# A change to a kernel

A Trainium2 kernel in Tile. Each change is traced through the code before it is run; then its result is given, and at the end why.

## The inputs

From the reference program:

~~~python
kernel_name = 'mk_decoder_preln_d1_seqx_r4_23ee3c'
~~~

The reference program's inputs, by name, type and shape:

~~~text
x: float32 [4, 512, 512]
ctx_512: float32 [4, 512, 128]
L0_attn_weight_qkv: float32 [3072, 512]
L0_attn_weight_proj: float32 [512, 2048]
L0_ffn_gate_w: float32 [8, 512]
L0_ffn_w1: float32 [8, 352, 512]
L0_ffn_w2: float32 [8, 352, 512]
L0_ffn_w3: float32 [8, 512, 352]
L0_ffn_sw1: float32 [704, 512]
L0_ffn_sw2: float32 [704, 512]
L0_ffn_sw3: float32 [512, 704]
~~~

## The kernel

This version passes the check below. Parts that the changes do not touch are left out, as marked.

~~~python
from contextlib import ExitStack
import concourse.bass as bass
import concourse.tile as tile
from concourse import mybir
from concourse.masks import make_causal_mask, make_identity
from concourse._compat import with_exitstack
F32 = mybir.dt.float32
BF16 = mybir.dt.bfloat16
AF = mybir.ActivationFunctionType
ALU = mybir.AluOpType
AX = mybir.AxisListType
PSUM = bass.MemoryType.PSUM
P = 128
B, S, HID = 4, 512, 512
NT = S // P
NC = HID // P
NKV, QPG, D = 4, 4, 128
XKV, XG, XD = 8, 4, 16
E, I = 8, 352
IS = 2 * I
NI = -(-IS // P)
TT = B * NT
NTILE = 36
# ... lines 24 to 30 left out
def decoder_kernel(
# ... lines 32 to 37 left out
    gateT: bass.AP,
# ... lines 39 to 45 left out
):
    nc = tc.nc
    const = ctx.enter_context(tc.tile_pool(name="const", bufs=1))
    xpool = ctx.enter_context(tc.tile_pool(name="xpool", bufs=1))
    small = ctx.enter_context(tc.tile_pool(name="small", bufs=4))
    ident = const.tile([P, P], F32, tag="ident", name="ident")
    make_identity(nc, ident)
    masks = const.tile([P, NT, P], F32, tag="masks", name="masks")
    make_causal_mask(nc, masks[:, 0, :], mask_val=MASK)
    ones16 = const.tile([P, P], BF16, tag="ones16", name="ones16")
    nc.gpsimd.memset(ones16, 1.0)
    tri16 = const.tile([P, P], BF16, tag="tri16", name="tri16")
    nc.gpsimd.affine_select(
        out=tri16,
        in_=ones16,
        compare_op=ALU.is_gt,
        fill=0.0,
# ... lines 63 to 76 stand in the diff
        back,
        pattern=[[1, TT]],
        base=-TT,
        channel_multiplier=0,
        allow_small_or_imprecise_dtypes=True,
    )
    rowsum = const.tile([P, TT], I32, tag="rowsum", name="rowsum")
    nc.gpsimd.iota(rowsum, pattern=[[0, B], [P // NT, NT]], base=0, channel_multiplier=1)
    rownum = const.tile([P, TT], F32, tag="rownum", name="rownum")
    mults = const.tile([P, TT], F32, tag="mults", name="mults")
    nc.gpsimd.iota(
        mults,
        pattern=[[P, TT]],
        base=0,
        channel_multiplier=0,
        allow_small_or_imprecise_dtypes=True,
    )
    tileno = const.tile([P, NTILE], F32, tag="tileno", name="tileno")
    nc.gpsimd.iota(
        tileno,
        pattern=[[1, NTILE]],
        base=0,
        channel_multiplier=0,
        allow_small_or_imprecise_dtypes=True,
    )
    mhalf = const.tile([P, NT], F32, tag="mhalf", name="mhalf")
    nc.gpsimd.memset(mhalf, -0.5)
    before = const.tile([P, E, E], F32, tag="before", name="before")
    nc.gpsimd.memset(before, 1.0)
    nc.gpsimd.affine_select(
# ... lines 107 to 109 left out
        fill=0.0,
        base=0,
        pattern=[[1, E], [-1, E]],
        channel_multiplier=0,
# ... lines 114 to 128 left out
    fixed = Ordered(nc.vector, True)
    xb = [xpool.tile([P, NT, HID], F32, tag=f"x{b}", name=f"x{b}") for b in range(B)]
    def norm_parts(b, dst, vector, gpsimd, engine):
        mv = small.tile([P, NT, 2], F32, tag="mv", name=f"mv{b}")
        def moments(s):
            st = small.tile([P, 6], F32, tag="st", name=f"st{b}_{s}")
            vector.bn_stats(st, xb[b][:, s, :])
            vector.bn_aggr(mv[:, s, :], st)
        rstd = small.tile([P, NT], F32, tag="rstd", name=f"rstd{b}")
        def scale():
            vector.tensor_scalar(rstd, mv[:, :, 1], EPS, None, ALU.add)
            gpsimd.tensor_tensor(rstd, rstd, mhalf, ALU.pow)
        def apply(s):
            engine.tensor_scalar(
                dst(s),
                xb[b][:, s, :],
                mv[:, s, 0:1],
                rstd[:, s : s + 1],
                ALU.subtract,
                ALU.mult,
            )
        return (
            [lambda s=s: moments(s) for s in range(NT)]
            + [scale]
            + [lambda s=s: apply(s) for s in range(NT)]
        )
    QSCALE = float(1.0 / D**0.5)
    Q = 32
    CELL = [0, 4, 7, 9]
# ... lines 158 to 172 stand in the diff
            "04 14 24 34 31 11 01 21 01 21 31 12 02 32 22 12 31 01 21 32 "
            "23 03 13 34 23 13 03 02 32 13 24 01 32 02 12 31 21 03 23 13 "
            "34 03 23 13 32 02 12 23 34 02 12 21 03 33 14 24 01 31"
        ).split()
    ]
    fpool = ctx.enter_context(tc.tile_pool(name="ffn", bufs=1))
    dram = ctx.enter_context(tc.tile_pool(name="dram", bufs=1, space=bass.MemoryType.DRAM))
    normed = dram.tile([B * S + 1, HID], F32, tag="normed", name="normed")
    late_pj = ctx.enter_context(ExitStack())
    pj = late_pj.enter_context(tc.tile_pool(name="proj", bufs=1, side="right"))
    late_wp = ctx.enter_context(ExitStack())
    wp = late_wp.enter_context(tc.tile_pool(name="wattn", bufs=1))
    NB = 4
    cqTs, ckTs, vpad, ctxs = [], [], [], []
    cxn = cxnT = ctxT = rows0 = rows1 = None
    def heads(t):
# ... lines 189 to 191 left out
    def five(tag, name, parts=(1,) * 5):
        t = wp.tile([P, 5 * S], F32, tag=tag, name=name)
        ends = [S * sum(parts[:k]) for k in range(len(parts) + 1)]
        return [t[:, i:j] for i, j in zip(ends, ends[1:])]
    def load_context(b, t):
        ctxs.append(t.rearrange("p (s d) -> p s d", s=NT))
        sync.dma_start(ctxs[b], cx[b].rearrange("(s p) d -> p s d", p=P))
    def turn_context(b, t):
        for s in range(NT):
            tensor.transpose(quarter(t, s), ctxs[b][:, s, :], ident)
        scalar.copy(ctxT, t)
    def turn_tokens(s, xn, t):
        for c in range(NC):
            tensor.transpose(quarter(t, c), xn[:, c * P : (c + 1) * P], ident)
        scalar.copy(
            cxnT[:, :, s * P : (s + 1) * P], t.rearrange("p (c d) -> p c d", c=NC)
# ... lines 208 to 224 left out
    with ExitStack() as ph:
        p2 = ph.enter_context(tc.tile_pool(name="a2", bufs=2))
        ps = ph.enter_context(tc.tile_pool(name="aps", bufs=2, space=PSUM))
        for s in range(NT):
            for p, r, n in lay(s):
                queue = nc.scalar if p else nc.sync
                queue.dma_start(xb[0][p : p + n, s, :], x[0, s * P + r : s * P + r + n])
        wqkv_v = wqkvT.rearrange("(c p) (g w) -> p c g w", p=P, g=NKV)
        wv = wp.tile([P, NC, NKV, D], F32, tag="wv", name="wv")
        wqk, wpr = [], []
        for g in range(NKV):
            t = wp.tile([P, NC, (QPG + 1) * D], F32, tag=f"wqk{g}", name=f"wqk{g}")
            for cols in [slice(h * D, (h + 1) * D) for h in (QPG, 0, 1, 2, 3)] if g == 0 else [
                slice(0, (QPG + 1) * D)
            ]:
                nc.sync.dma_start(t[:, :, cols], wqkv_v[:, :, g, cols])
            wqk.append(t)
            if g == 0:
                for c in range(NC):
                    nc.sync.dma_start(wv[:, c], wqkv_v[:, c, :, (QPG + 1) * D :])
            t = pj.tile([P, QPG, HID], F32, tag=f"wpr{g}", name=f"wpr{g}")
            nc.sync.dma_start(
                t,
                wprojT[g * QPG * D : (g + 1) * QPG * D].rearrange(
                    "(h p) d -> p h d", p=P
# ... lines 250 to 260 stand in the diff
            xns[b] = []
            def inputs(s):
                xns[b].append(p2.tile([P, HID], F32, tag="xn", name=f"{name}_{s}"))
                return xns[b][s]
            return norm_parts(b % B, inputs, fixed, nc.gpsimd, fixed)
        def norm_first():
            xns[0], parts = [], []
            def moments(s):
                st = small.tile([P, 6], F32, tag="st", name=f"fst{s}")
                mv = small.tile([P, 2], F32, tag="fmv", name=f"fmv{s}")
                rstd = small.tile([P, 1], F32, tag="frstd", name=f"frstd{s}")
                vector.bn_stats(st, xb[0][:, s, :])
                vector.bn_aggr(mv, st)
                vector.tensor_scalar(rstd, mv[:, 1:2], EPS, None, ALU.add)
                nc.gpsimd.tensor_tensor(rstd, rstd, mhalf[:, 0:1], ALU.pow)
                parts.append((mv, rstd))
            def apply(s):
                mv, rstd = parts[s]
                xn = p2.tile([P, HID], F32, tag="xn", name=f"xn0_{s}")
                vector.tensor_scalar(
                    xn, xb[0][:, s, :], mv[:, 0:1], rstd, ALU.subtract, ALU.mult
                )
                xns[0].append(xn)
# ... lines 284 to 289 left out
        def turn(b, s):
            if s == 0:
                xnTs[b] = p2.tile([P, NC, S], F32, tag="xnT", name=f"xnT{b}", bufs=1)
            t = ps.tile([P, NC, P], F32, tag="mm", name=f"xt{b}_{s}")
            for c in range(NC):
                tensor.transpose(t[:, c, :], xns[b][s][:, c * P : (c + 1) * P], ident)
            nc.scalar.copy(xnTs[b][:, :, s * P : (s + 1) * P], t)
        def product(name, operands, done):
            held = []
            def job(k, lhsT, rhs):
                if k == 0:
                    held.append(ps.tile([P, S], F32, tag="mm", name=name))
                tensor.matmul(
                    held[0], lhsT=lhsT, rhs=rhs, start=k == 0, stop=k == len(operands) - 1
                )
                if k == len(operands) - 1:
                    done(held[0])
            return [
                lambda k=k, o=o: job(k, *(o() if callable(o) else o))
                for k, o in enumerate(operands)
            ]
        def values(b):
            jobs = []
            vs[b] = dram.tile([NKV, Q, S // Q, D], F32, tag=f"vs{b}", name=f"vs{b}")
            for s in range(NT):
                def done(t, s=s):
                    v = p2.tile([P, HID], F32, tag="xn", name=f"v{b}_{s}")
                    nc.scalar.copy(v, t)
                    for k in range(P // Q):
                        nc.sync.dma_start(
                            vs[b][:, :, s * (P // Q) + k, :].rearrange("g r d -> r g d"),
                            v[k * Q : (k + 1) * Q].rearrange("r (g d) -> r g d", g=NKV),
                        )
                jobs += product(
                    f"pv{b}_{s}",
                    [
# ... lines 326 to 329 left out
                        for c in range(NC)
# ... lines 331 to 333 left out
            return jobs
        def spread(b, g):
            v4 = p2.tile([P, S // Q, D], F32, tag="v4", name=f"v4_{b}_{g}", bufs=1)
# ... lines 337 to 339 left out
        def project(b, g, h):
            def done(t):
                if h == QPG:
                    kT = p2.tile([P, S], F32, tag="kT", name=f"kT{b}_{g}")
                    nc.scalar.copy(kT, t)
                    kTs[b, g] = kT
                else:
                    qT = p2.tile([P, S], F32, tag="qT", name=f"qT{b}_{g}_{h}", bufs=3)
                    nc.scalar.mul(qT, t, QSCALE)
                    qTs[b, g, h] = qT
            return product(
                f"pq{b}_{g}_{h}",
                [(wqk[g][:, c, h * D : (h + 1) * D], xnTs[b][:, c, :]) for c in range(NC)],
                done,
            )
        def output(b, g):
            jobs = []
            for s in range(NT if b < B - 1 else 1):
                xs = xb[b][:, s, :]
                jobs += product(
                    f"pj{b}_{g}_{s}",
# ... lines 361 to 364 left out
                    lambda t, xs=xs: nc.vector.tensor_tensor(xs, t, xs, ALU.add),
                )
            return jobs
        def scores(u):
            b, g, h = u
            qT, kT = qTs.pop(u), kTs[b, g]
            pr = [
                p2.tile(
# ... lines 373 to 375 left out
                    name=f"pr{b}_{g}_{h}_{i}",
# ... lines 377 to 380 left out
            nmx = small.tile([P, NT], F32, tag="nmx", name=f"nmx{b}_{g}_{h}")
            sm = small.tile([P, NT], F32, tag="sm", name=f"sm{b}_{g}_{h}")
            def part(i):
                n = (i + 1) * P
                sc = ps.tile([P, S], F32, tag="sc", name=f"sc{b}_{g}_{h}_{i}")
                tensor.matmul(
                    sc[:, :n], lhsT=qT[:, i * P : n], rhs=kT[:, :n], start=True, stop=True
                )
                fixed.tensor_tensor(
                    sc[:, i * P : n], sc[:, i * P : n], masks[:, i, :], ALU.add
                )
                fixed.tensor_reduce(
                    nmx[:, i : i + 1], sc[:, :n], AX.X, ALU.max, negate=True
                )
                nc.scalar.activation(
                    pr[i],
                    sc[:, :n],
                    AF.Exp,
                    bias=nmx[:, i : i + 1],
                    accum_out=sm[:, i : i + 1],
                )
            def divide():
                rs = small.tile([P, NT], F32, tag="rs", name=f"rs{b}_{g}_{h}")
                fixed.reciprocal(rs, sm)
                for i in range(NT):
                    fixed.tensor_scalar(pr[i], pr[i], rs[:, i : i + 1], None, ALU.mult)
            def turn_blocks():
                if h == 0:
                    turned[b, g] = p2.tile(
                        [P, QPG, 10, P], F32, tag="prT", name=f"prT{b}_{g}", bufs=1
                    )
                to = turned[b, g][:, h]
                for i in range(NT):
                    for j in range(0, i + 1, 2):
# ... lines 415 to 417 left out
                        fixed.transpose(
# ... lines 419 to 421 left out
            return [lambda i=i: part(i) for i in range(NT)], divide, turn_blocks
        def bank_of(a, name):
            return ps.tile([P, QPG, NT, Q], F32, tag=f"po{a}", name=name, bufs=1)
        def attend(b, g):
            w, v4 = turned.pop((b, g)), v4s.pop((b, g))
            po = [bank_of(a, f"po{b}_{g}_{a}") for a in range(P // Q)]
            left = {}
            for a in range(P // Q):
                for n in range(S // Q):
                    j, k = divmod(n, P // Q)
                    i = j if (k + j) % NT <= (a + j) % NT else j + 1
                    if i < NT:
                        left.setdefault((a, NT - i), []).append((n, i))
            open_, todo = set(), [sum(1 for a, _ in SIDE if a == q) for q in range(P // Q)]
            for a, count in SIDE:
                n, i = left[a, count].pop(0)
                j, k = divmod(n, P // Q)
                rows = slice(a * Q, (a + 1) * Q)
                cell = CELL[j] + i - j
                todo[a] -= 1
                tensor.matmul(
                    po[a][:, :, i:, :],
                    lhsT=v4[rows, n, :],
                    rhs=w[rows, :, cell : cell + count, k * Q : (k + 1) * Q],
                    start=a not in open_,
                    stop=todo[a] == 0,
                )
                open_.add(a)
            assert not any(left.values())
# ... lines 451 to 463 stand in the diff
            for _ in range(count):
                tensor.transpose(idle[:, 0:P], ident, ident)
        for s, count in enumerate((20, 8, 9, 4)):
            keep_busy(count)
            turn(0, s)
            if s + 2 < NT:
                pinned = True
                apply(s + 2)
                pinned = False
# ... lines 473 to 478 stand in the diff
            if s < 0:
                turn_context(0, t)
            else:
                turn_tokens(s, xns[B][s], t)
        def claim_queries():
            nonlocal cqTs
            *cqTs, t = five("wqk0", "cq")
            load_context(0, t)
        def claim_keys():
            nonlocal ckTs, ctxT
            *ckTs, ctxT = five("wqk1", "ck")
        def claim_values():
            nonlocal rows0, rows1
            *some, t = five("wqk2", "cv", (2, 2, 1))
            vpad.extend(v.rearrange("p (s k d) -> p s k d", s=NT, k=XKV) for v in some)
            rows0, rows1 = t[0:XG], t[32 : 32 + XG]
            nc.gpsimd.memset(rows0, 0.0)
            nc.gpsimd.memset(rows1, 1.0)
            nc.sync.dma_start(normed[B * S : B * S + 1], rows0[0:1, :])
        def claim_tokens():
            nonlocal cxnT
            cxnT = wp.tile([P, NC, S], F32, tag="wv", name="cxnT")
# ... lines 501 to 522 left out
        for _ in range(2):
# ... lines 524 to 528 left out
        def quota(b, g, h):
            if b == 0:
                return ((5, 5, 4, 0) if g == 0 else (3, 5, 5, 3))[h]
            if b < B - 1 or g == 0:
                return ((3, 7, 6, 4) if g == 0 else (3, 6, 6, 4))[h]
            return NT if n == len(units) - 1 else LAST[h] + (n > len(units) - 6)
        for n, u in enumerate(units):
# ... lines 536 to 538 left out
            if b > 0 and (g, h) == (0, 0):
                begun = len(waiting) % NC
                waiting[begun:begun] = values(b)
                owed = begun + NT * NC
            if b == B - 1 and g * QPG + h > 10:
# ... lines 544 to 548 left out
            elif g + 1 < NKV:
                ahead = project(b, g + 1, QPG) + project(b, g + 1, 0)
            elif b + 1 < B:
# ... lines 552 to 554 left out
            if whole:
                left = len(waiting) % NC
                count = left + (NC if left < 2 else 0) + 2
# ... lines 558 to 561 left out
            def fill(*lists):
                for jobs in lists:
                    if jobs:
                        jobs.pop(0)()
                        return
            for k in range(NT):
                between[k]()
                if turns:
                    turns.pop(0)()
                    if whole and k == 1:
                        norms.pop(0)()
                        norms.pop(0)()
                if k == 1:
                    for job in later:
                        job()
                if k == 0 and early_turn:
                    fill(some, ahead)
# ... lines 579 to 584 stand in the diff
                ahead = project(b + 1, 0, QPG) + project(b + 1, 0, 0)
                while len(some) > 2:
                    fill(some)
            elif h == QPG - 1 and len(ahead) >= NC:
                for _ in range(max(1, len(some) - 2)):
                    fill(some)
            if h == 0 and n > 0:
                while ahead:
                    fill(ahead)
                fill(some)
                b_, g_, _ = units[n - 1]
                attend(b_, g_)
                waiting += output(b_, g_)
                if g > 0:
                    spread(b, g)
            while ahead or some:
                fill(ahead, some)
            if (g, h) == (0, 2):
                spread(b, 0)
            if b == B - 1:
                for job in early.get((g, h), []):
                    job()
        for job in later + waiting:
            job()
        prepare(0)
        attend(B - 1, NKV - 1)
# ... lines 611 to 617 stand in the diff
        nonlocal sh, sw12, swl, sw3, hT
        sh = late_sh.enter_context(tc.tile_pool(name="shared", bufs=1, side="right"))
        sw12 = sh.tile([P, NC, 2, IS - HALF], F32, tag="sw12", name="sw12")
        swl = sh.tile([P, NC, 2, HALF], F32, tag="swl", name="swl")
        sw3 = sh.tile([P, NI, HID], F32, tag="sw3", name="sw3")
        hT = [sh.tile([P, S], F32, tag=f"hT{j}", name=f"shT{j}") for j in range(NI)]
        w12 = [w.rearrange("(c p) i -> p c i", p=P) for w in (sw1T, sw2T)]
        moves = []
        for j in range(NI - 1):
            cols = slice(j * P, (j + 1) * P)
            moves += [(sw12[:, :, k, cols], w12[k][:, :, cols]) for k in range(2)]
        moves += [(swl[:, :, k, :], w12[k][:, :, IS - HALF :]) for k in range(2)]
        moves += [(sw3[:, j, :], sw3T[j * P : (j + 1) * P]) for j in range(NI - 1)]
        moves.append((sw3[HALF:, NI - 1, :], sw3T[IS - HALF :]))
        return [lambda to=to, of=of: sync.dma_start(to, of) for to, of in moves]
    sh = sw12 = swl = sw3 = hT = None
    fnTs = {}
    soon = []
    def group(jobs, bank, name, operands, done):
        held = []
        for k, (lhsT, rhs) in enumerate(operands):
            def job(k=k, lhsT=lhsT, rhs=rhs):
                if k == 0:
                    held.append(bank(name))
                tensor.matmul(
                    held[0], lhsT=lhsT, rhs=rhs, start=k == 0, stop=k == len(operands) - 1
                )
                if k == len(operands) - 1:
                    done(held[0])
            jobs.append(job)
    def add_to(b, s, store=False):
        def add(t):
            xs = xb[b][:, s, :]
            vector.tensor_tensor(xs, t, xs, ALU.add)
# ... lines 652 to 654 left out
        return add
    def shared_jobs(b, bank):
        jobs = []
        fn = fnTs[b]
        for j in range(NI - 1):
            sl = []
            def gate_(t, j=j, sl=sl):
                sl.append(sh.tile([P, S], F32, tag="sl", name=f"sl{b}_{j}", bufs=2))
                scalar.activation(sl[0], t, AF.Tanh, scale=0.5)
                vector.scalar_tensor_tensor(sl[0], sl[0], 1.0, t, ALU.add, ALU.mult)
            def mul(t, j=j, sl=sl):
                vector.scalar_tensor_tensor(hT[j], t, 0.5, sl[0], ALU.mult, ALU.mult)
            for k, done in enumerate((gate_, mul)):
                group(
                    jobs,
                    bank,
                    f"sh{b}_{j}_{k}",
                    [
                        (sw12[:, c, k, j * P : (j + 1) * P], fn[:, c, :])
                        for c in range(NC)
# ... lines 675 to 677 left out
        def both(t):
            sl = sh.tile([P, S], F32, tag="sl", name=f"sl{b}_l", bufs=2)
            scalar.activation(sl[:HALF], t[:HALF], AF.Tanh, scale=0.5)
            vector.scalar_tensor_tensor(
                sl[HALF:], sl[:HALF], 1.0, t[:HALF], ALU.add, ALU.mult
            )
            soon.append(
# ... lines 685 to 688 left out
        group(
            jobs,
            bank,
            f"sh{b}_l",
            [(swl[:, c].rearrange("p k i -> p (k i)"), fn[:, c, :]) for c in range(NC)],
            both,
        )
        for s in range(NT):
            cols = slice(s * P, (s + 1) * P)
            group(
                jobs,
                bank,
                f"sy{b}_{s}",
                [(hT[j][:, cols], sw3[:, j, :]) for j in range(NI - 1)]
                + [(hT[NI - 1][HALF:, cols], sw3[HALF:, NI - 1, :])],
                add_to(b, s, True),
            )
        return jobs
    with ExitStack() as ph:
        p1 = ph.enter_context(tc.tile_pool(name="c1", bufs=1))
        p2 = ph.enter_context(tc.tile_pool(name="c2", bufs=2))
        ps = ph.enter_context(tc.tile_pool(name="cps", bufs=1, space=PSUM))
        NU = B * XKV
        xn, *more = five("wqk3", "cxn", (4, 1))
        xn = xn.rearrange("p (s d) -> p s d", s=NT)
        for b in range(2, B):
# ... lines 715 to 721 stand in the diff
            parts = norm_parts(b, lambda s: xn[:, s, :], vector, gpsimd, gpsimd)
            apply = parts[NT + 1 :]
            parts[NT + 1 :] = [lambda: [job() for job in apply]]
            return parts + [lambda: pad_values(b)], [
                lambda: turn_context(b, single(f"tc{b}"))
            ] + [
                lambda s=s: turn_tokens(s, xn[:, s, :], single(f"tx{b}_{s}"))
                for s in range(NT)
            ]
        nmxs = {}
        def row_maxima(n, step, mm, tag="s1"):
            q, k = cqTs[n % NB], ckTs[n % NB]
            s, gp = divmod(step, 2)
            if step == 0:
                nmxs[n] = p2.tile([P, NT, XG], F32, tag="nmx", name=f"cnmx{n}")
            scs = [
                ps.tile([P, S], F32, tag=tag, name=f"s1_{n}_{step}_{i}", bufs=3)
                for i in range(2)
            ]
            for i in range(2):
                r = 32 * (2 * gp + i)
                mm.append(
# ... lines 744 to 758 left out
        def shift(n):
            t = single(f"tm{n}")
            tensor.transpose(
                t[: NT * XG, 0:P], nmxs.pop(n).rearrange("p s h -> p (s h)"), ident
# ... lines 763 to 770 left out
        def weights(n, step, mm, tag="s2"):
            q, k = cqTs[n % NB], ckTs[n % NB]
            t, gp = step // 2, 1 - step % 2
            scs = [
                ps.tile([P, S], F32, tag=tag, name=f"s2_{n}_{step}_{i}", bufs=3)
                for i in range(2)
            ]
            ws = [
                p2.tile([P, S], F32, tag="w", name=f"w{n}_{step}_{i}", bufs=10)
                for i in range(2)
            ]
            for i in range(2):
                r = 32 * (2 * gp + i)
                mm.append(
# ... lines 785 to 796 left out
        def gather(n, po, ws, t):
            b, kv = divmod(n, XKV)
            for h in range(XG):
                tensor.matmul(
                    po[32 * h : 32 * (h + 1), :],
# ... lines 802 to 806 left out
        def take(n, po):
            oT = p2.tile([P, S], F32, tag="oT", name=f"coT{n}")
            scalar.copy(oT, po)
            return oT
        def add_heads(n, oT):
            b, kv = divmod(n, XKV)
            t = single(f"to{n}")
            for s in range(NT):
                tensor.transpose(quarter(t, s), oT[:, s * P : (s + 1) * P], ident)
# ... lines 816 to 825 left out
            xs = xb[b][:, :, kv * 64 : (kv + 1) * 64]
            gpsimd.tensor_tensor(xs, xs, o.rearrange("p s g d -> p s (g d)"), ALU.add)
        def route(b):
            parts = norm_parts(
                b, lambda s: xn[:, s, :], vector, gpsimd, vector if b == B - 1 else gpsimd
            )
            apply = parts[NT + 1 :]
            parts[NT + 1 :] = [lambda: [job() for job in apply]]
            def tokens(s):
                if s == 0:
                    fnTs[b] = sh.tile([P, NC, S], F32, tag="fnT", name=f"fnT{b}")
                t = single(f"tf{b}_{s}")
                for c in range(NC):
                    tensor.transpose(quarter(t, c), xn[:, s, c * P : (c + 1) * P], ident)
                scalar.copy(
                    fnTs[b][:, :, s * P : (s + 1) * P],
                    t.rearrange("p (c d) -> p c d", c=NC),
                )
                if s == NT - 1:
                    for i in range(NT):
                        for p, r, n in lay(i):
                            at = b * S + i * P + r
                            sync.dma_start(normed[at : at + n], xn[p : p + n, i, :])
# ... lines 849 to 869 stand in the diff
            pb = p1.tile([P, NT, E], F32, tag="pb", name=f"pb{b}", bufs=2)
            gt = p1.tile(full, F32, tag="gt", name=f"gt{b}")
            ge = p1.tile(full, F32, tag="ge", name=f"ge{b}")
            mine = pb.unsqueeze(3).to_broadcast(full)
            theirs = pb.unsqueeze(2).to_broadcast(full)
            these = slice(b * NT, (b + 1) * NT)
            def exp():
                vector.tensor_reduce(mx, lg, AX.X, ALU.max)
                vector.tensor_tensor(
                    pb, lg, mx.unsqueeze(2).to_broadcast([P, NT, E]), ALU.subtract
                )
                scalar.activation(pb, pb, AF.Exp)
            def divide():
                vector.tensor_reduce(mx, pb, AX.X, ALU.add)
                vector.reciprocal(mx, mx)
                vector.tensor_tensor(
# ... lines 886 to 891 left out
            def count():
# ... lines 893 to 896 left out
                vector.tensor_reduce(ranks[:, these, :], gt, AX.X, ALU.add)
# ... lines 898 to 901 left out
        spare = ["fill", "s2", "s2", "s2"]
        def bank(name):
            tag = "fill" if busy else spare[0]
            spare.append(spare.pop(0))
            return ps.tile([P, S], F32, tag=tag, name=name, bufs=3 if tag == "s2" else 1)
        jobs, fill, po, last, oT = [], [], None, None, None
        for s in range(NT):
            group(
                fill,
                bank,
                f"pl{s}",
                [
                    (last_outs[g][h][:, s * P : (s + 1) * P], wpr[g][:, h, :])
                    for g in range(0 if s > 0 else NKV - 1, NKV)
                    for h in range(QPG)
                ],
                add_to(B - 1, s),
            )
        def run(some, count):
            for job in some[:count]:
                if job is not None:
                    job()
            del some[:count]
# ... lines 925 to 927 left out
        def catch_up():
            run(soon, len(soon))
# ... lines 930 to 932 left out
        for i in range(0, LAG, 2):
# ... lines 934 to 936 left out
            run(mm, 4)
            run(after, 2)
            run(fill, 2)
# ... lines 940 to 943 left out
        for i in range(LAG, NU * 8):
# ... lines 945 to 947 left out
            if i == SWAP:
                run(fill, len(fill))
# ... lines 950 to 960 left out
            if whole:
                run(fill, -(-2 * len(fill) // (SWAP - i)) if i < SWAP else 2)
# ... lines 963 to 969 left out
            if b < B - 1:
                if u == XKV - 3 and step == 0:
                    moments, turn = enter(b + 1)
                if u >= XKV - 3 and moments:
                    run(moments, 1)
                if whole and (u == XKV - 2 and step > 3 or u == XKV - 1):
                    run(turn, 1 if u == XKV - 2 or step == 0 else 2)
            if mstep == 0:
                nextpo = ps.tile([P, S], F32, tag="po", name=f"cpo{m}")
            if whole:
                held = ws
            else:
                po = nextpo
                last = (m, po, ws + held, mstep // 2)
            if oT is not None and mstep == 4:
                add_heads(*oT)
                if oT[0] % XKV == XKV - 1:
                    b = oT[0] // XKV
                    parts, tokens = route(b)
                    jobs += [None] + parts + [None] * (2 if b > 0 else 1)
                    for job in tokens:
                        jobs += [(job,)] + [None] * (b > 0)
                    def more(b=b):
                        fill.extend(logits(b, bank, lambda lg: jobs.extend(choose(b, lg))))
                        fill.extend(shared_jobs(b, bank))
                    jobs.append(more)
                oT = None
            if jobs and not isinstance(jobs[0], tuple):
                run(jobs, 1)
            elif jobs and whole:
                jobs.pop(0)[0]()
            if i > SWAP:
                run(loads, 1)
        for i in range(NU * 8 - LAG, NU * 8, 2):
# ... lines 1004 to 1006 left out
            run(mm, 4)
            run(list(exps), 2)
            catch_up()
            run(fill, 2)
            if i == NU * 8 - LAG:
                shift(NU - 1)
            oT = finish(last) or oT
            if mstep == 0:
                po = ps.tile([P, S], F32, tag="po", name=f"cpo{m}")
            last = (m, po, ws[1] + ws[0], mstep // 2)
            if mstep == 2:
                add_heads(*oT)
                oT = None
            run(jobs, 2)
        run(fill, 4)
        oT = finish(last)
        busy = False
        run(fill, 4)
        add_heads(*oT)
# ... lines 1026 to 1032 stand in the diff
        parts = logits(B - 1, single, lambda lg: chosen.extend(choose(B - 1, lg)))
# ... lines 1034 to 1043 stand in the diff
    late_wp.close()
    wall = ctx.enter_context(tc.tile_pool(name="wall", bufs=1))
    w1all = wall.tile([P, E, NC, I], F32, tag="w1all", name="w1all")
    w2all = wall.tile([P, E, NC, I], F32, tag="w2all", name="w2all")
    slots, gains = [], []
    with ExitStack() as ph:
# ... lines 1050 to 1057 stand in the diff
            nc.tensor.matmul(
                pos[:, d:, :],
                lhsT=ones16,
                rhs=sel[:, : TT - d, :],
                start=False,
                stop=d == TT - 1,
            )
        tot = ps.tile([P, E], F32, tag="tot", name="tot")
        for d in range(TT):
            nc.tensor.matmul(
                tot, lhsT=ones16, rhs=sel[:, d, :], start=d == 0, stop=d == TT - 1
            )
        full = p2.tile([P, E, TT], F32, tag="full", name="full")
        nc.vector.scalar_tensor_tensor(
            full,
            tot.unsqueeze(2).to_broadcast([P, E, TT]),
            float(-P // 2),
            mults.unsqueeze(1).to_broadcast([P, E, TT]),
            ALU.add,
# ... lines 1077 to 1079 left out
        nc.vector.tensor_reduce(ntile, full, AX.X, ALU.add)
# ... lines 1081 to 1085 left out
        nc.vector.tensor_reduce(first, ahead, AX.X, ALU.add)
        end = p2.tile([P, E], F32, tag="end", name="end")
        nc.vector.tensor_tensor(end, first, ntile, ALU.add)
# ... lines 1089 to 1096 left out
        nc.vector.tensor_reduce(nth, ahead, AX.X, ALU.add)
        shift = p2.tile([P, E], F32, tag="shift", name="shift")
        nc.vector.tensor_scalar(
            shift, end, float(-P), float(NTILE * P - P // 2), ALU.mult, ALU.add
        )
        nc.vector.scalar_tensor_tensor(shift, nth, float(-P // 2), shift, ALU.mult, ALU.add)
        nc.vector.scalar_tensor_tensor(half, nth, 1.0, half, ALU.add, ALU.mult)
# ... lines 1104 to 1116 left out
        nc.vector.tensor_reduce(its, ahead, AX.X, ALU.add)
# ... lines 1118 to 1125 left out
        nc.vector.tensor_reduce(whose, past, AX.X, ALU.add)
        owner = fpool.tile([P, SINGLE], I32, tag="owner", name="owner")
        nc.vector.tensor_scalar(owner, whose[:, :SINGLE], float(E - 1), None, ALU.min)
        nc.vector.scalar_tensor_tensor(
# ... lines 1130 to 1133 left out
            ALU.add,
            ALU.min,
        )
        owners = fpool.tile([P, E], I32, tag="owners", name="owners")
        nc.vector.tensor_scalar(owners, its, float(E - 1), None, ALU.min)
        rare = fpool.tile([P, 1], I32, tag="rare", name="rare")
        nc.vector.tensor_tensor(rare, its[:, 0:1], its[:, 1:2], ALU.min)
        nc.vector.tensor_scalar(first, first, float(P), None, ALU.mult)
        slot = p2.tile([P, TT, E], F32, tag="slot", name="slot")
        nc.vector.tensor_tensor(
            slot, pos, first.unsqueeze(1).to_broadcast([P, TT, E]), ALU.add
# ... lines 1145 to 1152 left out
        nc.vector.tensor_tensor(slot, slot, over, ALU.add)
        for k in range(2):
# ... lines 1155 to 1158 left out
            at = p2.tile([P, TT], F32, tag="at", name=f"at{k}")
            nc.vector.tensor_reduce(at, mine, AX.X, ALU.add)
            t = fpool.tile([P, TT], I32, tag=f"slots{k}", name=f"slots{k}")
            nc.vector.tensor_copy(t, at)
            slots.append(t)
# ... lines 1164 to 1166 left out
            t = fpool.tile([P, TT], F32, tag=f"gains{k}", name=f"gains{k}")
            nc.vector.tensor_reduce(t, mine, AX.X, ALU.add)
            gains.append(t)
# ... lines 1170 to 1173 left out
        parts = []
        for op, value in ((ALU.bitwise_and, P - 1), (ALU.arith_shift_right, 7)):
# ... lines 1176 to 1179 left out
            parts.append(f)
        place, tile_ = parts
        pick = ps.tile([P, 5, NTILE], F32, tag="pick", name="pick")
        for k in range(2):
# ... lines 1184 to 1193 left out
            nc.vector.tensor_tensor(
                at_place,
                column.unsqueeze(1).to_broadcast([P, TT, P]),
# ... lines 1197 to 1199 left out
            nc.vector.tensor_tensor(
                nums[:, :, 0],
                in_tile,
                rownum.unsqueeze(2).to_broadcast([P, TT, NTILE]),
# ... lines 1204 to 1212 left out
            for i in range(3):
                g = p2.tile([P, TT], BF16, tag=f"g{i}", name=f"g{k}_{i}")
# ... lines 1215 to 1221 left out
                if i < 2:
                    left = p2.tile([P, TT], F32, tag=f"left{i}", name=f"left{k}_{i}")
# ... lines 1224 to 1234 left out
        nc.vector.tensor_scalar(own, pick[:, 0], float(B * S), None, ALU.add)
        picked = fpool.tile([P, NTILE], I32, tag="picked", name="picked")
        nc.vector.scalar_tensor_tensor(picked, pick[:, 1], float(P), own, ALU.mult, ALU.add)
        by_half = []
        for k in range(2):
            t = fpool.tile([P, PAIRS], I32, tag=f"half{k}", name=f"half{k}")
            nc.vector.tensor_copy(t, picked[:, SINGLE:])
            nc.vector.memset(t[(1 - k) * P // 2 : (2 - k) * P // 2], B * S)
            by_half.append(t)
        gain = fpool.tile([P, NTILE], F32, tag="gain", name="gain")
        nc.vector.tensor_copy(gain, pick[:, 2])
        nc.vector.tensor_tensor(gain, pick[:, 3], gain, ALU.add)
        nc.vector.tensor_tensor(gain, pick[:, 4], gain, ALU.add)
# ... lines 1248 to 1250 left out
            nc.sync.dma_start(w1all[:, e], w1T[e].rearrange("(c p) i -> p c i", p=P))
            nc.sync.dma_start(w2all[:, e], w2T[e].rearrange("(c p) i -> p c i", p=P))
        xgs, xTs = {}, {}
        def gather_rows(t):
            xg = rx.tile([P, HID], F32, tag="xg", name=f"xg{t}", bufs=4)
            nc.gpsimd.indirect_dma_start(
                out=xg,
                out_offset=None,
                in_=normed,
                in_offset=bass.IndirectOffsetOnAxis(ap=picked[:, t : t + 1], axis=0),
            )
            xgs[t] = xg
        def turn_rows(t, ps, bufs=2):
            xT = rx.tile([P, NC, P], F32, tag="xT", name=f"xT{t}")
            bank = ps.tile([P, NC, P], F32, tag="t", name=f"xt{t}", bufs=bufs)
            for c in range(NC):
# ... lines 1267 to 1276 stand in the diff
            gather_rows(t)
        for t in range(2):
            turn_rows(t, ps, 1)
        for job in jobs[-12:]:
            job()
    late_sh.close()
    rows = out.rearrange("b s d -> (b s) d")
    with ExitStack() as ph:
        wl = ph.enter_context(tc.tile_pool(name="wall3", bufs=1, side="right"))
        p2 = ph.enter_context(tc.tile_pool(name="r2", bufs=2))
        ps = ph.enter_context(tc.tile_pool(name="rps", bufs=2, space=PSUM))
        w3all = wl.tile([P, E, len(IC), HID], F32, tag="w3all", name="w3all")
        for e in range(E):
            nc.sync.dma_start(
                w3all[:, e, 0:2, :], w3T[e, 0:256].rearrange("(c p) d -> p c d", p=P)
            )
# ... lines 1293 to 1299 left out
        def copy_second(t):
            k = 2 * (t - SINGLE) + 1
            e = number_of(owners[0:1, k : k + 1], mybir.EngineType.DVE)
            for w, to in (
                (w1all, xb[0][:, :, 0:I]),
                (w2all, xb[1][:, :, 0:I]),
                (w3all, xb[2][:, 0 : len(IC), :]),
# ... lines 1307 to 1329 left out
        def project(t, e, w, tag):
            h = ps.tile([P, I], F32, tag=tag, name=f"{tag}_{t}")
            for c in range(NC):
                for some, of in parts_of(t, e, w):
                    tensor.matmul(
# ... lines 1335 to 1338 left out
                        stop=c == NC - 1,
                    )
            return h
        def turn_hidden(t, hm):
            ht = ps.tile([P, len(IC), P], F32, tag="ht", name=f"ht{t}", bufs=1)
            for ic, (i0, m) in enumerate(IC):
                tensor.transpose(ht[:m, ic, :], hm[:, i0 : i0 + m], ident)
# ... lines 1346 to 1349 left out
        def leave(t, e, hT):
            y = ps.tile([P, HID], F32, tag="y", name=f"y{t}", bufs=1)
            parts = parts_of(t, e, w3all)
            for ic, (_, m) in enumerate(IC):
                for some, of in parts:
# ... lines 1355 to 1367 left out
            ):
                nc.gpsimd.indirect_dma_start(
# ... lines 1370 to 1373 left out
                    bounds_check=B * S - 1,
                    oob_is_err=False,
                    compute_op=ALU.add,
                )
        BEHIND = 4
        _, (w,) = nc.values_load_multi_w_load_instructions(
# ... lines 1380 to 1396 left out
        for n, t in enumerate(order):
# ... lines 1398 to 1408 left out
            if 1 < n + 1 < len(order):
                turn_rows(order[n + 1], ps)
# ... lines 1411 to 1413 left out
            late.append((t, e, hm))
# ... lines 1415 to 1420 left out
        with tc.If(w < E):
            t = SINGLE
            gather_rows(t)
            turn_rows(t, ps)
# ... lines 1425 to 1445 left out
):
# ... lines 1447 to 1449 left out
    laid = {
# ... lines 1451 to 1454 left out
        "gateT": np.swapaxes(L0_ffn_gate_w, 0, 1),
# ... lines 1456 to 1464 left out
    for name, a in laid.items():
        a = np.ascontiguousarray(a)
        arrays[f"in_{name}"] = a
        args.append(
            nc.dram_tensor(
# ... lines 1470 to 1472 left out
    args.append(nc.dram_tensor("out_0", (B, S, HID), F32, kind="ExternalOutput").ap())
# ... lines 1474 to 1477 left out
~~~

## The check

Each version is built for the chip and then run in the instruction-level simulator with its race detector on. The run must end, and the outputs must be finite and agree with the reference within bounds. A version can fail by a data race, a semaphore race, a deadlock, NaN or inf, wrong values, a read of memory that it has not written, or a refusal by the build. The simulator fills memory that was never written with NaN and refuses most reads of bytes that still belong to an earlier tile. Tile gives a tile its slot at its first write; tiles of one tag take their slots in the order in which the code first writes them, while other ready work may be reordered; a deadlock over slots is found when the kernel is built. The race detector takes semaphore waits and drains, with what follows from them, as order. Queue order serves between TensorE's matmuls and transposes, except in the row-tile case below; on another engine it does not order a compute instruction's write after an earlier compute instruction's read, whatever the distance. It also counts as data races, when nothing orders them, two engines on one PSUM bank and 32-partition quadrant, reads included; two matmuls from different row tiles of one tiling mode into one bank and quadrant; and two Pool instructions in which different Q7 cores both read or both write the same 16 partitions, the cores being counted from each operand's start partition. A wait on an engine's compute instruction covers its earlier compute instructions. Most reads of SBUF or PSUM bytes last written under another tensor's name are refused, padding included.

## Change 1, to the kernel above

~~~diff
--- before.py
+++ after.py
@@ -63,14 +63,6 @@
         base=0,
         pattern=[[1, P]],
         channel_multiplier=-1,
-    )
-    column = const.tile([P, P], F32, tag="column", name="column")
-    nc.gpsimd.iota(
-        column,
-        pattern=[[1, P]],
-        base=0,
-        channel_multiplier=0,
-        allow_small_or_imprecise_dtypes=True,
     )
     back = const.tile([P, TT], F32, tag="back", name="back")
     nc.gpsimd.iota(
@@ -158,15 +150,16 @@
     def lay(s):
         r = Q * s
         return [(0, r, P - r)] + ([(P - r, 0, r)] if r else [])
-    def masks_and_rows():
+    def more_masks():
         for s in range(1, NT):
             n = P - Q * s
             nc.gpsimd.tensor_copy(masks[:, s, :], masks[:, 0, :])
             nc.gpsimd.memset(masks[:n, s, n:], 0.0)
             for p in range(n, P, Q):
                 nc.gpsimd.memset(masks[p : p + Q, s, :n], MASK)
-        nc.vector.tensor_scalar(rowsum, rowsum, P - 1, None, ALU.bitwise_and)
-        nc.vector.tensor_copy(rownum, rowsum)
+    def rows_of_tiles():
+        fixed.tensor_scalar(rowsum, rowsum, P - 1, None, ALU.bitwise_and)
+        fixed.tensor_copy(rownum, rowsum)
     SIDE = [
         tuple(int(c) for c in w)
         for w in (
@@ -250,11 +243,11 @@
                 ),
             )
             wpr.append(t)
-            if g + 1 < B:
+            for b in {1: (1,), NKV - 1: range(2, B)}.get(g, ()):
                 for s in range(NT):
                     for p, r, n in lay(s):
                         nc.sync.dma_start(
-                            xb[g + 1][p : p + n, s, :], x[g + 1, s * P + r : s * P + r + n]
+                            xb[b][p : p + n, s, :], x[b, s * P + r : s * P + r + n]
                         )
         xns, xnTs, vs, v4s, kTs, qTs, turned, outs = {}, {}, {}, {}, {}, {}, {}, {}
         def norm(b, name):
@@ -451,13 +444,15 @@
             o = pj.tile([P, QPG, S], F32, tag="oT", name=f"oT{b}_{g}", bufs=NKV)
             by_block = o.rearrange("p h (i a r) -> p a h i r", i=NT, r=Q)
             for a in range(P // Q):
-                nc.scalar.copy(by_block[:, a], po[a])
+                if a % 2 and (b, g) == (B - 1, NKV - 1):
+                    fixed.tensor_copy(by_block[:, a], po[a])
+                else:
+                    nc.scalar.copy(by_block[:, a], po[a])
             outs[b, g] = [o[:, h] for h in range(QPG)]
         units = [(b, g, h) for b in range(B) for g in range(NKV) for h in range(QPG)]
         pinned = True
         apply = norm_first()
         pinned = False
-        masks_and_rows()
         idle = ps.tile([P, S], F32, tag="sc", name="idle")
         bank_of(0, "unused")
         def keep_busy(count):
@@ -473,6 +468,7 @@
         keep_busy(5)
         for job in project(0, 0, QPG) + project(0, 0, 0):
             job()
+        more_masks()
         waiting, ahead, norms = values(0), [], []
         def enter_tile(s):
             t = ps.tile([P, S], F32, tag="mm", name=f"tx0_{s}")
@@ -579,6 +575,8 @@
                 elif not whole:
                     fill(ahead, some)
             later = [divide, turn_blocks]
+            if n == 0:
+                rows_of_tiles()
             if len(norms) > 2 or norms and b == B - 1 and g * QPG + h > 12:
                 norms.pop(0)()
             if whole:
@@ -611,7 +609,9 @@
         last_outs = [outs[B - 1, g] for g in range(NKV)]
     probs = fpool.tile([P, TT, E], F32, tag="probs", name="probs")
     ranks = fpool.tile([P, TT, E], F32, tag="ranks", name="ranks")
-    gate = fpool.tile([P, NC, E], F32, tag="gate", name="gate")
+    COL = P // NC
+    gate = fpool.tile([P, NC, COL], F32, tag="gate", name="gate")
+    stack = fpool.tile([P, E], F32, tag="stack", name="stack")
     HALF = P // 2
     late_sh = ctx.enter_context(ExitStack())
     def open_shared():
@@ -715,7 +715,13 @@
             more.append(p1.tile([P, S], F32, tag=f"ctx{b}", name=f"ctx{b}"))
         for b in range(1, B):
             load_context(b, more[b - 1])
-        sync.dma_start(gate, gateT.rearrange("(c p) e -> p c e", p=P))
+        gpsimd.memset(gate, 0.0)
+        sync.dma_start(gate[:, :, 0:E], gateT.rearrange("(c p) e -> p c e", p=P))
+        gpsimd.tensor_copy(stack, ident[:, 0:E])
+        for c in range(1, NC):
+            gpsimd.tensor_tensor(
+                stack, stack, ident[:, c * COL : c * COL + E], ALU.add
+            )
         def single(name):
             return ps.tile([P, S], F32, tag="s1", name=name, bufs=3)
         def enter(b):
@@ -849,21 +855,30 @@
             return parts, [lambda s=s: tokens(s) for s in range(NT)]
         def logits(b, bank, then):
             held = []
-            def part(s):
-                if s == 0:
-                    t = bank(f"lg{b}")[:, 0 : NT * E]
-                    held.append(t.rearrange("p (s e) -> p s e", e=E))
+            def chunks():
+                t = bank(f"lc{b}")
                 for c in range(NC):
                     tensor.matmul(
-                        held[0][:, s, :],
-                        lhsT=fnTs[b][:, c, s * P : (s + 1) * P],
-                        rhs=gate[:, c, :],
-                        start=c == 0,
-                        stop=c == NC - 1,
+                        t[c * COL : (c + 1) * COL, :],
+                        lhsT=gate[:, c, :],
+                        rhs=fnTs[b][:, c, :],
+                        start=True,
+                        stop=True,
                     )
-                if s == NT - 1:
-                    then(held[0])
-            return [lambda s=s: part(s) for s in range(NT)]
+                held.append(p1.tile([P, S], F32, tag="lc", name=f"lcs{b}"))
+                scalar.copy(held[0], t)
+            def sums():
+                t = bank(f"lg{b}")[:, 0 : NT * E].rearrange("p (s e) -> p s e", e=E)
+                for s in range(NT):
+                    tensor.matmul(
+                        t[:, s, :],
+                        lhsT=held[0][:, s * P : (s + 1) * P],
+                        rhs=stack,
+                        start=True,
+                        stop=True,
+                    )
+                then(t)
+            return [chunks, lambda: None, sums, lambda: None]
         def choose(b, lg):
             full = [P, NT, E, E]
             mx = small.tile([P, NT], F32, tag="gmx", name=f"gmx{b}")
@@ -1026,7 +1041,7 @@
         run(jobs, len(jobs))
         parts, tokens = route(B - 1)
         run(parts, len(parts))
-        while len(fill) > 24:
+        while len(fill) > 20:
             run(fill, 1)
             catch_up()
         chosen = []
@@ -1034,10 +1049,10 @@
         for s in range(NT):
             tokens[s]()
             run(fill, 3)
-            if s > 0:
-                parts[s - 1]()
-                run(fill, 2)
-        parts[NT - 1]()
+        chunks, _, sums, _ = parts
+        chunks()
+        run(fill, 4)
+        sums()
         run(chosen, len(chosen))
         run(fill, len(fill))
         pinned = pinned_mm = False
@@ -1050,8 +1065,22 @@
         ps = ph.enter_context(tc.tile_pool(name="dps", bufs=1, space=PSUM))
         pd = ph.enter_context(ExitStack())
         p2 = pd.enter_context(tc.tile_pool(name="d2", bufs=1))
+        jobs = shared_jobs(
+            B - 1, lambda name: ps.tile([P, S], F32, tag="fill", name=name, bufs=4)
+        )
+        EARLY = 2 * NC
+        for job in jobs[:EARLY]:
+            job()
         sel = p2.tile([P, TT, E], BF16, tag="sel", name="sel")
         nc.vector.tensor_scalar(sel, ranks, 1.5, None, ALU.is_lt)
+        column = p2.tile([P, P], F32, tag="column", name="column")
+        nc.gpsimd.iota(
+            column,
+            pattern=[[1, P]],
+            base=0,
+            channel_multiplier=0,
+            allow_small_or_imprecise_dtypes=True,
+        )
         pos = ps.tile([P, TT, E], F32, tag="pos", name="pos")
         nc.tensor.matmul(pos, lhsT=tri16, rhs=sel, start=True, stop=False)
         for d in range(1, TT):
@@ -1267,10 +1296,7 @@
                 tensor.transpose(bank[:, c, :], xgs[t][:, c * P : (c + 1) * P], ident)
             nc.scalar.copy(xT, bank)
             xTs[t] = xT
-        jobs = shared_jobs(
-            B - 1, lambda name: ps.tile([P, S], F32, tag="fill", name=name, bufs=4)
-        )
-        for job in jobs[:-12]:
+        for job in jobs[EARLY:-12]:
             job()
             run(soon, len(soon))
         for t in range(3):
~~~

### Trace

1. The diff, hunk by hunk.
   - `column` leaves pool `const` (512 B per partition).
   - `masks_and_rows` splits into `more_masks` (Pool) and `rows_of_tiles` (`fixed`, VectorE).
   - The loads of `xb[1..3]` move to g = 1 and g = 3.
   - The last `attend` copies `po[1]` and `po[3]` on VectorE.
   - `more_masks()` is called after the first projections, and `rows_of_tiles()` at n = 0.
   - `gate` becomes [P, NC, 32] and `stack` [P, 8] is added to `fpool`. `gate` is zeroed and then loaded in part, and `stack` is summed from `ident`.
   - `logits` becomes chunks/sums with SBUF tag "lc" in `p1`.
   - The tail threshold goes from 24 to 20, and the four parts are called differently.
   - In the d phase, 8 shared jobs run first and `column` is made in `d2`. The middle jobs are `jobs[EARLY:-12]`.

2. Does `column` have a reader before its new write? The printed reader is `column.unsqueeze(1)` in the pick loop, after `iota` in the same pool `d2`. Unprinted uses cannot be judged. The iota pattern is unchanged, so its values 0..127 stand.

3. Masks. `masks[:, s, :]` for s = 1..3 is first read by `fixed.tensor_tensor(... masks[:, i, :])` in `part(i)`, called in the units loop. `more_masks()` stands before that loop. The copy of block 0 precedes the memsets of the same bytes, in the same relative order as before. With s = 1, n = 96: copy, memset of rows 0..95 in columns 96..127, memset of rows 96..127 in columns 0..95. The copy and the memset at row 96 are served by different Q7 cores. They touch the same bytes of the tile, so Tile's access history gives them a semaphore.

4. Rows. `rowsum` comes from a Pool iota, and VectorE ands it with 127 and casts it to `rownum`. `fixed` is bound near the top. The only printed reader is in the d phase.

5. Loads of x. g = 0: nothing; g = 1: b = 1; g = 2: nothing; g = 3: b = 2, 3. Together with `xb[0]` before the loop, all four tiles are written before any `norm` of them is traced. Each `lay(s)` pair covers 128 rows as before.

6. VectorE copy in `attend(3, 3)`. The source is PSUM tile `po[a]`, one bank (4·4·32·4 = 2048 B). The destination is SBUF fp32 with three free dims (h, i, r), as ScalarE writes it. Could ScalarE and VectorE collide? a = 0, 2 and a = 1, 3 lie in tags `po0..po3`, four separate banks, so no quadrant of a bank is shared. Readers of `outs` wait through Tile on both engines.

7. Router arithmetic. `gate[:, c, 0:8]` holds weight rows c·128+p, and columns 8..31 are zero. The memset covers the whole tile and the DMA overlaps it, so Tile orders them. Chunk c writes `t[32c:32c+32, :]` with K = 128, M = 32, N = 512: one bank, column tile c. c = 0 fills rows 0..31 and c = 3 fills rows 96..127, so every row that `scalar.copy(held[0], t)` reads is written. `start=True` clears only its own quadrant, as the PSUM page describes. All four span all rows, so no row tiles differ.

8. Sums. `stack[p, e]` is the sum over c of ident[p, 32c+e], so it is 1 at p = 32c+e. The Pool adds have all operands at partition 0. The matmul with lhsT = `held[0][:, s*P:(s+1)*P]` gives out[token, e] = Σc lc[32c+e, token], the full 512-long product. For s = 3 it writes columns 24..31. Each `start=True` clears bits for the bank but not data, and nothing accumulates later. The layout p, s, e matches what `choose` took. The rounding order changes slightly, at fp32 level.

9. Could the single "fill" bank deadlock? While busy, `bank` gives tag "fill" with one slot. The order is `lc` tile, copied and free; then `lg` tile, read by `exp` inside `choose`; then shared group 0, which needs the slot. If a shared matmul were traced before the `exp` readers, a cycle over slots might arise. The old list had four jobs with `then` in the fourth. The new one is chunks, none, sums, none. With `run(fill, 2)`, trip one takes chunks and none, trip two takes sums and none, and `sums` traces the `exp` readers through `choose` before the next fill trip. The old third and fourth parts fell in the same trip. The shared list is 5·2·4 + 4 + 24 = 68 and logits stays 4, so parity for later batches is unchanged. The pl list is 4 + 3·16 = 52, also even, and SWAP flushes it.

10. The extra `bank` call per batch rotates `spare` once more. Does the phase matter after `busy = False`? Each group finishes with `done` before the next bank is taken, so either tag is free again in program order.

11. Tail. Token 0 of batch 3 takes the one-slot `fnT`, so batch 2's readers of it must be traced earlier. The last 24 fill jobs are the sy groups (4 × 6), reading only `hT` and `sw3`. At 20 left, four of group 0's six are done, and no `fnT` reader remains. Then 3·4 = 12 run, leaving 8; chunks; 4 more; sums; choice; the last 4. Chunks comes after all four `tokens(s)`, so all 512 columns exist. The "lc" slot was last read by batch 2's sums, already traced.

12. d phase. `EARLY` = 8 is exactly j = 0's gate and mul groups; the middle slice starts at j = 1, and none is dropped or doubled. `soon` is filled only in `both`, later. `hT[0]` was read by batch 2's sy jobs, all run. Banks: fill 4, pos, tot, pick, t 1 = 8, as before. `late_sh` closes later, so `fnTs[3]` is live.

13. Space. In phase a, x 32768, wp 49152 and pj 65536 give 147456, and printed a2 tags bring it close to the limit of about 208 KiB; the size of `pr` is left out, so no total can be formed. The change itself is −512 (`column`) + 384 (`gate`) + 32 (`stack`) = −96 B, so phase a shrinks. Phase c gains 2048 for "lc", but loses the phase a pools (about 60 KB), against roughly 20480 + 4096 + 4096 of c tiles plus small ones. Phase d: `column` moves within it, net +416 B on about 190 KB before `d2`, whose total is partly unseen. Little growth, small risk.

14. Weighing. No fault was followed to an end. The riskiest new access is the `lg` tile in the one-slot "fill" bank, closed by `return [chunks, lambda: None, sums, lambda: None]`, which keeps the readers ahead of the next group. Next is the `fnT` reuse at threshold 20, closed by the 24 sy jobs. What remains is unseen space in phase d and hidden scheduling lines. The forecast is a pass.

Verdict before the run: it passes the check (chance of passing: 84 in 100).

### Result

The version passed the check.

## Why change 1 passed

A near version deadlocked:

~~~text
DeadlockException: Deadlock detected!
Tile sy0_0_8235 (needed by I-8236, InstMatmult from kernel.py::113) is waiting for a slot of tag 'fill' of pool 'cps' (bufs=1); all of that tag's slots are held by sh0_l_8159.
If the tiles on a line above must be live at the same time, raise bufs= for their tag or give some of them another tag.
  line 1500, in kernel: with tile.TileContext(nc) as tc:
~~~

From that version to this one:

~~~diff
--- before.py
+++ after.py
@@ -879,5 +879,5 @@
                     )
                 then(t)
-            return [chunks, lambda: None, sums]
+            return [chunks, lambda: None, sums, lambda: None]
         def choose(b, lg):
             full = [P, NT, E, E]
@@ -1050,5 +1050,5 @@
             tokens[s]()
             run(fill, 3)
-        chunks, _, sums = parts
+        chunks, _, sums, _ = parts
         chunks()
         run(fill, 4)
~~~

The place most easily broken is the one-slot `fill` bank while `busy` holds. In `both`, part of the work on the `sh{b}_l` bank is put into `soon`, and `catch_up()` traces it only between two calls of `run(fill, 2)`, never inside one.

With `return [chunks, lambda: None, sums, lambda: None]`, logits gives 4 jobs. Shared work up to the end of `sh{b}_l` is 5·2·4 + 4 = 44, so that group ends at job 48. This is a pair boundary, and `sy{b}_0` opens in the next pair, after the deferred work can be traced.

The near version returned 3 parts. The group then ended at job 47, the first of a pair, and job 48 was the first matmul of `sy0_0`. It asked for the slot before `soon` had run. The message says this: `sy0_0_8235` waits for tag `fill` (bufs=1), held by `sh0_l_8159`. The code gives the pairing and the message gives the slot. The body appended to `soon` is left out, so the blocked reader is likely the second multiply of `both`. The added empty job is what restores the pairing. The build finds this deadlock, so nothing would reach a chip.

The trace in hindsight. The forecast was right, but the main closure guards the wrong pair. Step 9 counted lengths and kept them even, which is the deciding fact, yet tied it to `lg` and shared group 0.

Step 14 repeats that the line "keeps the readers ahead of the next group"; the protected pair the run shows is `sh0_l` before `sy0_0`. In the near version `sums` shared a pair with the first matmul of `sh0_0_0`, but `choose` calls `exp` inside `sums`, so that group opened after the readers of `lg` were traced, and the message shows that `lg` had released the slot by the time of `sy0_0`.

Step 10's conclusion does not follow from its ground: "so either tag is free again in program order". The `done` of `sh{b}_l` is `both`, which leaves work for `soon`, so the end of `done` does not free that bank. In the tail, `chunks` opens while `sy2_2` has 2 of 6 jobs to go, and `sums` while `sy2_3` has 4 of 6 to go, but both take their banks from `single` (tag `s1`), outside the rotation.

Step 13's space rested on left-out lines; the pass settles it, along with the tail's slots.

To carry over. When a change alters the number of jobs in a list drained in fixed batches, recount where each one-slot group ends in its batch, and check that deferred readers such as those in `soon` are traced before the next group of that tag opens.
